# A change to a kernel

A Trainium2 kernel in raw Bass. Each change is traced through the code before it is run; then its result is given, and at the end why.

## The inputs

From the reference program:

~~~python
kernel_name = 'mk_metaformer_d1_conv_nchw128_r2_2fcd9e'
~~~

The reference program's inputs, by name, type and shape:

~~~text
x: float32 [4, 64, 32, 32]
L0_conv_offset_w: float32 [18, 64, 3, 3]
L0_conv_offset_b: float32 [18]
L0_conv_mask_w: float32 [9, 64, 3, 3]
L0_conv_mask_b: float32 [9]
L0_conv_weight: float32 [64, 64, 3, 3]
L0_conv_bn_gamma: float32 [64]
L0_conv_bn_beta: float32 [64]
L0_conv_bn_mean: float32 [64]
L0_conv_bn_var: float32 [64]
L0_ffn_sigma: float32 [16]
L0_ffn_phi: float32 [2048, 16]
L0_ffn_M_u: float32 [4, 3, 64, 64]
L0_ffn_M_phi_plus: float32 [4, 16, 64, 64]
L0_ffn_M_phi_minus: float32 [4, 16, 64, 64]
L0_ffn_log_weights: float32 [4]
L0_ffn_gumbel: float32 [4]
~~~

## The kernel

This version passes the check below. Parts that the changes do not touch are left out, as marked.

~~~python
import numpy as np
import concourse.bass as bass
from concourse import mybir
from contextlib import ExitStack
F32, F16, I32 = mybir.dt.float32, mybir.dt.float16, mybir.dt.int32
ALU, ACT, AX = mybir.AluOpType, mybir.ActivationFunctionType, mybir.AxisListType
P = 128
B, C, H, W = 4, 64, 32, 32
T = H * W
BP = B // 2
NJ = T // (2 * P)
NQ = BP * NJ
NR = 2 * NQ
BLK = 4
TAPS = 9
NOFF = 3 * TAPS
NCH = 32
ROW = 4 * C
SIDE = H + 1
IMAGE = SIDE * W + 1
PH, PW = H + 2, W + 2
K = 16
HALF = T // 2
BRANCHES = 4
HLEN = HALF + 2
HPAD = P + 2
HROW = HPAD + HALF + 2
START = 2
LN1_EPS, LN2_EPS, BN_EPS = 1e-6, 1e-5, 1e-5
U_SCALE = 32.0
PHI_SCALE = 256.0
SEGS = [(0, HALF // 8), (HALF // 8, HALF // 4), (HALF // 4, HALF // 2), (HALF // 2, HALF)]
RSQRT_SEED = float(0x5F3759DF)
TAP_HALVES = (range(0, 5), range(5, 9))
WARM_UP = 9
HOSTED_AT = ((3, 4, 5), (11, 12, 13))
ODD_TOKENS_AT, LAGS_AT, TOKENS_AT = 3, 5, 10
def metaformer_kernel(nc, x, offset_w, offset_b, mask_w, mask_b, weight, gamma, beta, mean, var,
                      sigma, phi, m_u, m_plus, m_minus, log_weights, gumbel, ident_in, grid_in, first_row_in, out):
    ctx = ExitStack()
    with ctx:
        def sb(name, shape, dt=F32):
            return ctx.enter_context(nc.sbuf_tensor(name, shape, dt))
        def sem(name):
            return ctx.enter_context(nc.semaphore(name))
        def dram(name, shape, dt=F32):
            return nc.dram_tensor(name, shape, dt, kind="Internal").ap()
        def ap(a, offset, dims):
            return bass.AP(a.tensor, offset, dims)
        table = [dram(f"corner_table{i}", [2 * IMAGE + 1, 2 * C]) for i in range(BP)]
        corners = [t for t in table]
        hankel = dram("filter_rows", [K, 4, HROW], F16)
        ident_swap = sb("ident_swap", [P, 3, P])
        ident, swap = ident_swap[:, 0, :], ident_swap[:, 1, :]
# ... lines 55 to 58 left out
        ones = sb("ones", [K, P])
# ... lines 60 to 63 left out
        bn_col = sb("bn_col", [C, 2])
# ... lines 65 to 69 left out
        pos = sb("pos", [P, BLK, TAPS, 2])
        pos_i = sb("pos_i", [P, BLK, TAPS, 2], I32)
        corner = sb("corner", [P, BLK, TAPS, 2])
        frac = sb("frac", [P, BLK, TAPS, 2])
        anti = sb("anti", [P, BLK, TAPS, 2])
        my = sb("my", [P, 2, BLK, TAPS])
        idx_f = sb("idx_f", [P, BLK, TAPS])
        idx = sb("idx", [P, 2, BLK, TAPS], I32)
        G = sb("G", [P, BLK, TAPS, ROW])
        V = sb("V", [P, 2, TAPS * C])
        vT = sb("vT", [P, 2, 5, P])
        y_chan = sb("y_chan", [P, P])
        expo = sb("expo", [P, 2, C])
        sil = sb("sil", [P, 2, C])
        cen = sb("cen", [P, 2, C])
        sq = sb("sq", [P, 2, C])
        st2 = sb("st2", [P, 6, 2])
        u_tok = sb("u_tok", [P, 2 * C])
        u_hi = sb("u_hi", [P, NQ, 2, 2, C], F16)
        u_lo = sb("u_lo", [P, NQ, 2, 2, C], F16)
        f_max = sb("f_max", [K, 4])
        f_diag = sb("f_diag", [K, K])
        sig = sb("sig", [P, 4, K])
        f_scale = sb("f_scale", [P, K])
        br = sb("br", [P, 10, BRANCHES])
        w_diag = sb("w_diag", [P, BRANCHES, 3, P])
        mu_raw = sb("mu_raw", [C, BRANCHES, 3 * C])
        mu = sb("mu", [P, 4, 3, C])
        u_conv = sb("u_conv", [P, 2, 2, 2, P])
        o_sb = sb("o_sb", [P, 2, 2 * P])
        mixed = sb("mixed", [P, 2, P])
        filt = sb("filt", [P, K * 2 * HLEN])
        filt_h = filt[:].bitcast(F16).rearrange("s (k p h c) -> s k p h c", k=K, p=2, h=2)
        mixw = sb("mixw", [P, 4, 2, K * C])
        mixw_flat = mixw[:].rearrange("c s p k -> c (s p k)")
        late = 8 * 2 * HLEN
        m_raw = filt[:, late:late + 4096].rearrange("d (r m k e) -> d r m (k e)", r=BRANCHES, m=2, k=8)
        n_pad_flat = filt[:, late + 4096:late + 4096 + BP * PH * PW]
        n_pad = n_pad_flat.rearrange("c (b y x) -> c b y x", b=BP, y=PH)
        off_ch = filt[:, late + 6408:late + 7432].rearrange("n (b s) -> n b s", b=2)
        w_raw = filt[0:C, late + 7432:late + 8008]
# ... lines 111 to 115 left out
        f_rows = filt[0:K, 2048:2048 + 2 * HROW].bitcast(F16).rearrange("k (p h c) -> k p h c", p=2, h=2)
# ... lines 117 to 120 left out
        bank = [ctx.enter_context(nc.psum_tensor(f"bank{i}", [P, 512], F32)) for i in range(8)]
        conv_ps, acc_ps = bank[0:2], bank[2:4]
        val_ps, tail_ps = bank[4:6], bank[6]
        off_bank = ((bank[7], bank[3]), (bank[2], bank[3]))
        scale_ps = bank[2]
        wts = bank[7][:, 0:2 * BLK * TAPS * 4].rearrange("s (z k t n) -> s z k t n", z=2, k=BLK, t=TAPS)
        tok_ps = [a[:, 256:256 + P] for a in acc_ps]
        y_ps, y_chan_ps = tail_ps[:, 256:256 + 2 * C], tail_ps[:, 384:384 + P]
        s_x = [sem(f"s_x{i}") for i in range(BP)]
        s_ident, s_const, s_woff, s_w, s_bn, s_phi, s_mats, s_small = (
            sem(n) for n in ("s_ident", "s_const", "s_woff", "s_w", "s_bn", "s_phi", "s_mats", "s_small"))
        ones_ready = sem("ones_ready")
        zeroed, border_stored = sem("zeroed"), sem("border_stored")
        table_stored = [[sem(f"table_stored{i}{j}") for j in range(2)] for i in range(BP)]
        x_reversed = sem("x_reversed")
        x_turned, x_copied, n_ready, n_turned, n_copied = (
            sem(n) for n in ("x_turned", "x_copied", "n_ready", "n_turned", "n_copied"))
        woff_ready, woff_turned, woff_copied = sem("woff_ready"), sem("woff_turned"), sem("woff_copied")
        w_ready, w_turned, w_copied = sem("w_ready"), sem("w_turned"), sem("w_copied")
        phi_turned, f_rows_ready, f_rows_stored = sem("phi_turned"), sem("f_rows_ready"), sem("f_rows_stored")
        diag_ready, f_scale_ready, f_scale_done = sem("diag_ready"), sem("f_scale_ready"), sem("f_scale_done")
        w_diag_ready, mats_summed, mu_summed = sem("w_diag_ready"), sem("mats_summed"), sem("mu_summed")
        mats_ready, mu_ready, uT_zeroed = sem("mats_ready"), sem("mu_ready"), sem("uT_zeroed")
        off_done, off_laid, off_turned, off_copied, mask_exp = (
# ... lines 145 to 149 left out
        val_copied, y_done, y_exp, y_used, u_ready = (
            sem(n) for n in ("val_copied", "y_done", "y_exp", "y_used", "u_ready"))
        val_turned, y_convolved, y_copied = sem("val_turned"), sem("y_convolved"), sem("y_copied")
        u_turned, u_copied = sem("u_turned"), sem("u_copied")
        filt_loaded = [sem(f"filt_loaded{k}") for k in range(K)]
        conv_done = [sem(f"conv_done{i}") for i in range(2)]
        conv_copied = [sem(f"conv_copied{i}") for i in range(2)]
        pass_mixed, mixed_copied, pass_turned = sem("pass_mixed"), sem("mixed_copied"), sem("pass_turned")
        out_copied, out_stored = sem("out_copied"), [sem(f"out_stored{i}") for i in range(2)]
        dve_step = sem("dve_step")
        pool_marks, pe_marks, dve_marks, act_marks = (sem(f"{n}_marks") for n in ("pool", "pe", "dve", "act"))
        N_SMALL = 3
        N_MATS = 5 * BRANCHES
        block = ctx.enter_context(nc.Block())
        def load_matrices(engine, i, m, branches):
            for r in branches:
                for kh in range(2):
                    engine.dma_start(m_raw[C * kh:C * kh + C, r, i, :].rearrange("d (k e) -> d k e", k=8),
                                     ap(m, (r * K + 8 * kh) * C * C, [[C, C], [C * C, 8], [1, C]])).then_inc(s_mats, 16)
        def store_image(engine, bp, b2, cy):
            engine.wait_ge(n_ready, b2 + 1 if bp == 0 else 3)
            for x1 in range(2):
                first = 1 + b2 * IMAGE + (H - 8 * NJ + 1 - cy) * W + x1
                engine.dma_start(ap(table[bp], first * 2 * C + cy * C, [[4 * C, P], [8 * W * 2 * C, NJ], [1, C]]),
                                 n_tok[:, NJ * bp:NJ * bp + NJ, b2, x1, :]).then_inc(table_stored[bp][b2], 16)
        @block.sync
        def _(sp):
            sp.dma_start(x_ch[:, 0, :], ap(x, 0, [[T, P], [1, T]])).then_inc(s_x[0], 16)
            sp.dma_start(ident_swap[:], ident_in).then_inc(s_ident, 16)
            sp.dma_start(w_off_raw[0:2 * TAPS, :], ap(offset_w, 0, [[C * TAPS, 2 * TAPS], [1, C * TAPS]])).then_inc(s_woff, 16)
            sp.dma_start(w_off_raw[2 * TAPS:NOFF, :], ap(mask_w, 0, [[C * TAPS, TAPS], [1, C * TAPS]])).then_inc(s_woff, 16)
            sp.dma_start(grid[:], grid_in).then_inc(s_const, 16)
            sp.dma_start(first_row[:], first_row_in).then_inc(s_const, 16)
            sp.dma_start(off_bias[:, 0:2 * TAPS], ap(offset_b, 0, [[0, P], [1, 2 * TAPS]])).then_inc(s_const, 16)
            sp.dma_start(off_bias[:, 2 * TAPS:NOFF], ap(mask_b, 0, [[0, P], [1, TAPS]])).then_inc(s_const, 16)
            sp.dma_start(phi_sb, ap(phi, 0, [[2 * K, P], [2 * P * K, NJ], [1, 2 * K]]).rearrange("s j (p k) -> s j p k", p=2)
                         ).then_inc(s_phi, 16)
            sp.dma_start(x_ch[:, 1, :], ap(x, 2 * C * T, [[T, P], [1, T]])).then_inc(s_x[1], 16)
            sp.wait_ge(zeroed, 1)
            for bp in range(BP):
                for first in (2 * C, 2 * C * (1 + H * W) + C):
                    sp.dma_start(ap(table[bp], first, [[IMAGE * 2 * C, 2], [2 * C, W], [1, C]]), zeros[:, 0:C]
                                 ).then_inc(border_stored, 16)
                sp.dma_start(ap(table[bp], 0, [[IMAGE * 2 * C, 3], [1, 2 * C]]), zeros[0:3, :]).then_inc(border_stored, 16)
            load_matrices(sp, 0, m_plus, range(BRANCHES))
            store_image(sp, 0, 0, 0)
            store_image(sp, 0, 1, 0)
            load_matrices(sp, 1, m_minus, range(2, BRANCHES))
            for r in range(BRANCHES):
                sp.dma_start(mu_raw[:, r, :].rearrange("d (i e) -> d i e", i=3),
                             ap(m_u, r * 3 * C * C, [[C, C], [C * C, 3], [1, C]])).then_inc(s_mats, 16)
            for b2 in range(2):
                for cy in range(2):
                    store_image(sp, 1, b2, cy)
            def load_filters(ks):
                for k in ks:
                    sp.dma_start(filt_h[:, k].rearrange("s p h c -> s (p h) c"),
                                 ap(hankel, k * 4 * HROW + HPAD - 2 - (P - 1), [[1, P], [HROW, 4], [1, HLEN]])
                                 ).then_inc(filt_loaded[k], 16)
            sp.wait_ge(f_rows_ready, 1)
            sp.dma_start(ap(hankel, 0, [[4 * HROW, K], [1, 4 * HROW]]), f_rows.rearrange("k p h c -> k (p h c)")
                         ).then_inc(f_rows_stored, 16)
            sp.wait_ge(f_rows_stored, 16)
            load_filters(range(8))
            sp.wait_ge(mats_summed, 4 * BRANCHES)
            sp.wait_ge(off_turned, 2 * BP)
            sp.wait_ge(w_ready, 2)
            load_filters(range(8, K))
        @block.gpsimd
        def _(pool):
            pool.memset(zeros[:], 0.0).then_inc(zeroed, 1)
            pool.memset(n_pad_flat, 0.0)
            pool.memset(w_off[:], 0.0).then_inc(zeroed, 1)
            pool.wait_ge(border_stored, 16 * 3 * BP)
            for bp in range(BP):
                for q in range(4 * bp, 4 * bp + 4):
                    if q:
                        pool.wait_ge(idx_ready, q + 2)
                    for k in range(BLK):
                        pool.wait_ge(v_ready[k % 2], START + 2 * q + k // 2 - 1)
                        if q == 0 and k < 2:
                            pool.wait_ge(idx_ready, k + 1)
                        if q % NJ == 0 and k < 2:
                            pool.wait_ge(table_stored[bp][k], 16 * 4)
                        for tap in range(TAPS):
                            pool.indirect_dma_start(
                                G[:, k, tap, :], None, corners[bp],
                                bass.IndirectOffsetOnAxis(ap=idx[:, q % 2, k, tap:tap + 1], axis=0)
                            ).then_inc(gathered[k], 16)
        @block.vector
        def _(dve):
            steps = [0]
            def link(ins):
                steps[0] += 1
                ins.then_inc(dve_step, 1)
                dve.wait_ge(dve_step, steps[0])
            def rsqrt(y, v, t):
                link(dve.tensor_scalar(t.bitcast(I32), v.bitcast(I32), 1, None, ALU.logical_shift_right))
                link(dve.tensor_scalar(y.bitcast(I32), t.bitcast(I32), -1.0, RSQRT_SEED, ALU.mult, ALU.add))
                for _ in range(3):
                    link(dve.scalar_tensor_tensor(t, y, -0.5, y, ALU.mult, ALU.mult))
                    link(dve.tensor_tensor(t, t, v, ALU.mult))
                    link(dve.scalar_tensor_tensor(y, t, 1.5, y, ALU.add, ALU.mult))
            for s in (*v_ready, y_used):
                dve.sem_inc(s, START)
            dve.memset(ones[:], 1.0).then_inc(ones_ready, 1)
            dve.memset(f_rows, 0.0)
            def reverse_pixels(bp):
                dve.wait_ge(s_x[bp], 16)
                dve.tensor_copy(x_rev[:, bp, :], x_ch[:, bp, ::-1]).then_inc(x_reversed, 1)
            reverse_pixels(0)
            dve.wait_ge(s_woff, 32)
            raw = w_off_raw.rearrange("o (c t) -> o t c", t=TAPS)
            dve.tensor_copy(w_off_dup[:, :, 0, :], raw)
            dve.tensor_copy(w_off_dup[:, :, 1, :], raw).then_inc(woff_ready, 1)
            def normalise_pixels(bp, b2s):
                g = 8 * len(b2s)
                images = slice(b2s[0], b2s[-1] + 1)
                at = slice(8 * b2s[0], 8 * b2s[0] + g)
                qs = slice(NJ * bp, NJ * bp + NJ)
                xs = x_tok[:, qs, :, images].rearrange("s q p b c -> s (q p) b c")
                cent = centred[:, C * 8 * b2s[0]:C * (8 * b2s[0] + g)].rearrange("s (g b c) -> s g b c", g=8, c=C)
                tmp = squared[:, C * 8 * b2s[0]:C * (8 * b2s[0] + g)].rearrange("s (g b c) -> s g b c", g=8, c=C)
                st = [stat[:, i, at].rearrange("s (g b) -> s g b", g=8) for i in range(6)]
                shape = [P, 8, len(b2s), C]
                dve.wait_ge(x_copied, 2 * (bp + 1))
                link(dve.tensor_reduce(st[0], xs, AX.X, ALU.add))
                link(dve.tensor_scalar(st[1], st[0], 1.0 / C, None, ALU.mult))
                link(dve.tensor_tensor(cent, xs, st[1].unsqueeze(3).broadcast_to(shape), ALU.subtract))
                link(dve.tensor_tensor(tmp, cent, cent, ALU.mult))
                link(dve.tensor_reduce(st[2], tmp, AX.X, ALU.add))
                link(dve.tensor_scalar(st[3], st[2], 1.0 / C, LN1_EPS, ALU.mult, ALU.add))
                rsqrt(stat[:, 4, at], stat[:, 3, at], stat[:, 5, at])
                for b2 in b2s:
                    for p in range(2):
                        last = dve.tensor_tensor(n_tok[:, qs, b2, 1 - p, :][:, ::-1],
                                                 cent.rearrange("s (q p) b c -> s q p b c", p=2)[:, :, p, b2 - b2s[0]],
                                                 st[4].rearrange("s (q p) b -> s q p b", p=2)[:, :, p, b2 - b2s[0]].unsqueeze(2).broadcast_to([P, NJ, C]),
                                                 ALU.mult)
                last.then_inc(n_ready, 1)
            def offsets(bp, b2):
                dve.wait_ge(off_turned, 2 * bp + b2 + 1)
                dst = offs[:, 4 * bp:4 * bp + 4, b2::2, :].rearrange("s (g j) p n -> s g (j p) n", g=2)
                src = off_bank[bp][b2][:, 0:256].rearrange("s (m g n) -> s g m n", m=4, g=2)
                dve.tensor_tensor(dst, grid[:].rearrange("s (g m) n -> s g m n", g=2), src[:, :, :, 0:NOFF], ALU.subtract).then_inc(off_copied, 1)
                dve.wait_ge(off_copied, 2 * bp + b2 + 1)
            def masks(bp):
                m = mask[:, 4 * bp:4 * bp + 4].rearrange("s q k t -> s (q k t)")
                dve.wait_ge(mask_exp, bp + 1)
                link(dve.tensor_scalar(m, m, 1.0, None, ALU.add))
                link(dve.reciprocal(m, m))
            def positions(q, ks=slice(0, BLK)):
                o = offs[:, q, ks, 0:2 * TAPS].rearrange("s k (t a) -> s k t a", a=2)
                n = o.shape[1]
                at, at_i, low = pos[:, ks], pos_i[:, ks], corner[:, ks]
                link(dve.tensor_scalar(at, o, 0.0, float(H + 1), ALU.max, ALU.min))
                link(dve.tensor_copy(at_i, at))
                link(dve.tensor_tensor(low, at_i, at, ALU.is_gt))
                link(dve.tensor_tensor(low, at_i, low, ALU.subtract))
                link(dve.tensor_scalar(low, low, float(H), None, ALU.min))
                dve.tensor_tensor(frac[:, ks], at, low, ALU.subtract)
                link(dve.scalar_tensor_tensor(idx_f[:, ks], low[:, :, :, 0], float(W), low[:, :, :, 1], ALU.mult, ALU.add))
                dve.tensor_tensor(idx[:, q % 2, ks], idx_f[:, ks], first_row[:, ks].unsqueeze(2).broadcast_to([P, n, TAPS]), ALU.add
                                  ).then_inc(idx_ready, 1)
            def weights(q):
                slot, mk = q % 2, mask[:, q]
                link(dve.tensor_scalar(anti[:], frac[:], -1.0, 1.0, ALU.mult, ALU.add))
                dve.scalar_tensor_tensor(anti[:, :, :, 1], corner[:, :, :, 1], 0.5, anti[:, :, :, 1], ALU.is_gt, ALU.mult)
                dve.scalar_tensor_tensor(frac[:, :, :, 1], corner[:, :, :, 1], W - 0.5, frac[:, :, :, 1], ALU.is_lt, ALU.mult)
                dve.tensor_tensor(my[:, 0], mk, anti[:, :, :, 0], ALU.mult)
                link(dve.tensor_tensor(my[:, 1], mk, frac[:, :, :, 0], ALU.mult))
                for cy in range(2):
                    dve.tensor_tensor(wts[:, slot, :, :, cy], my[:, cy], anti[:, :, :, 1], ALU.mult)
                    last = dve.tensor_tensor(wts[:, slot, :, :, 2 + cy], my[:, cy], frac[:, :, :, 1], ALU.mult)
                link(last)
            def branch_logits():
                dve.wait_ge(s_small, 16 * N_SMALL)
                link(dve.tensor_tensor(br[:, 2, :], br[:, 0, :], br[:, 1, :], ALU.add))
                link(dve.tensor_reduce(br[:, 3, 0:1], br[:, 2, :], AX.X, ALU.max))
                dve.tensor_scalar(br[:, 4, :], br[:, 2, :], br[:, 3, 0:1], None, ALU.subtract).then_inc(br_ready, 1)
                for r in range(BRANCHES):
                    dve.memset(br[:, 8, r:r + 1], float(BRANCHES - r))
            def branch_weights():
                dve.wait_ge(br_exp, 1)
                link(dve.reciprocal(br[:, 3, 2:3], br[:, 3, 1:2]))
                link(dve.tensor_scalar(br[:, 6, :], br[:, 5, :], br[:, 3, 2:3], None, ALU.mult))
                link(dve.tensor_reduce(br[:, 3, 3:4], br[:, 6, :], AX.X, ALU.max))
                link(dve.scalar_tensor_tensor(br[:, 7, :], br[:, 6, :], br[:, 3, 3:4], br[:, 8, :], ALU.is_ge, ALU.mult))
                link(dve.tensor_reduce(br[:, 3, 0:1], br[:, 7, :], AX.X, ALU.max))
                link(dve.tensor_scalar(br[:, 7, :], br[:, 7, :], br[:, 3, 0:1], None, ALU.is_equal))
                link(dve.tensor_tensor(br[:, 7, :], br[:, 7, :], br[:, 6, :], ALU.subtract))
                link(dve.tensor_tensor(br[:, 9, :], br[:, 7, :], br[:, 6, :], ALU.add))
                both = ident_swap[:, 2, :].rearrange("c (h d) -> c h d", h=2)
                for r in range(BRANCHES):
                    for v in range(3):
                        dst = w_diag[:, r, v, :].rearrange("c (h d) -> c h d", h=2)
                        if v == 0:
                            last = dve.tensor_scalar(dst, both, br[:, 9, r:r + 1], None, ALU.mult)
                            continue
                        for h in range(2):
                            sign = 1.0 if h == v - 1 else -1.0
                            last = dve.tensor_scalar(dst[:, h], both[:, h], br[:, 9, r:r + 1], sign, ALU.mult, ALU.mult)
                last.then_inc(w_diag_ready, 1)
            def spectrum_scales():
                rsqrt(sig[:, 1, :], sig[:, 0, :], sig[:, 2, :])
                link(dve.tensor_tensor(sig[:, 1, :], sig[:, 1, :], sig[:, 0, :], ALU.mult))
                rsqrt(sig[:, 3, :], sig[:, 1, :], sig[:, 2, :])
                link(dve.tensor_tensor(sig[:, 3, :], sig[:, 3, :], sig[:, 1, :], ALU.mult))
            def main_weights():
                dve.wait_ge(s_bn, 16 * 6)
                bn = bn_row[C:C + 1]
                tmp = expo[C:C + 1]
                link(dve.tensor_scalar(bn[:, 3, :], bn[:, 3, :], BN_EPS, None, ALU.add))
                rsqrt(tmp[:, 0, :], bn[:, 3, :], tmp[:, 1, :])
                link(dve.tensor_tensor(bn[:, 0, :], bn[:, 0, :], tmp[:, 0, :], ALU.mult))
                link(dve.tensor_tensor(bn[:, 2, :], bn[:, 2, :], bn[:, 0, :], ALU.mult))
                dve.tensor_tensor(w_main[C:C + 1, 4, :], bn[:, 1, :], bn[:, 2, :], ALU.subtract).then_inc(w_ready, 1)
                dve.wait_ge(s_w, 16)
                link(dve.tensor_scalar(bn_col[:, 1:2], bn_col[:, 1:2], BN_EPS, None, ALU.add))
                rsqrt(st2[0:C, 0, 0:1], bn_col[:, 1:2], st2[0:C, 1, 0:1])
                link(dve.tensor_tensor(bn_col[:, 0:1], bn_col[:, 0:1], st2[0:C, 0, 0:1], ALU.mult))
                dve.tensor_scalar(w_scaled[:].rearrange("o (t c) -> o t c", t=TAPS),
                                  w_raw.rearrange("o (c t) -> o t c", t=TAPS), bn_col[:, 0:1], None, ALU.mult
                                  ).then_inc(w_ready, 1)
            def filter_rows():
                dve.wait_ge(phi_turned, 1)
                for par in range(2):
                    last = dve.tensor_reduce(f_max[:, 2 + par:3 + par], val_ps[par][0:K, :], AX.X, ALU.max, apply_absolute_value=True)
                link(last)
                link(dve.tensor_tensor(f_max[:, 0:1], f_max[:, 2:3], f_max[:, 3:4], ALU.max))
                link(dve.tensor_scalar(f_max[:, 0:1], f_max[:, 0:1], 1e-30, 1.0 / PHI_SCALE, ALU.max, ALU.mult))
                link(dve.reciprocal(f_max[:, 1:2], f_max[:, 0:1]))
                for par in range(2):
                    row = f_rows[:, par, :, HPAD:HPAD + HALF]
                    link(dve.tensor_scalar(row[:, 0, :], val_ps[par][0:K, :], f_max[:, 1:2], None, ALU.mult))
                    last = dve.scalar_tensor_tensor(row[:, 1, :], val_ps[par][0:K, :], f_max[:, 1:2], row[:, 0, :], ALU.mult, ALU.subtract)
                last.then_inc(f_rows_ready, 1)
                link(dve.reciprocal(f_max[:, 2:3], f_max[:, 1:2]))
                dve.tensor_scalar(f_diag[:], ident[0:K, 0:K], f_max[:, 2:3], None, ALU.mult).then_inc(diag_ready, 1)
            def weigh(q, p, b2):
                k = 2 * p + b2
                dve.wait_ge(gathered[k], 16 * TAPS * (q + 1))
                g = G[:, k].rearrange("s t (n c) -> s (t n) c", c=C)
                w = wts[:, q % 2, k].rearrange("s t n -> s (t n)").unsqueeze(2).broadcast_to([P, 4 * TAPS, C])
                link(dve.tensor_tensor(g, g, w, ALU.mult))
                link(dve.tensor_tensor(G[:, k, :, 0:2 * C], G[:, k, :, 0:2 * C], G[:, k, :, 2 * C:4 * C], ALU.add))
                if b2 == 0:
                    dve.wait_ge(val_turned, START + 2 * q + p)
                dve.tensor_tensor(V[:, b2].rearrange("s (t c) -> s t c", c=C), G[:, k, :, 0:C], G[:, k, :, C:2 * C], ALU.add
                                  ).then_inc(v_ready[b2], 1)
            def activate(q, p):
                r = 2 * q + p
                x2 = x_tok[:, q, p]
                dve.wait_ge(y_exp, r + 1)
                link(dve.tensor_scalar(expo[:], expo[:], 1.0, None, ALU.add))
                link(dve.reciprocal(sil[:], expo[:]))
                dve.tensor_tensor(sil[:], y_ps.rearrange("s (b c) -> s b c", b=2), sil[:], ALU.mult).then_inc(y_used, 1)
                dve.wait_ge(y_used, START + r + 1)
                link(dve.tensor_tensor(x2, x2, sil[:], ALU.add))
            def normalise(q, p):
# ... lines 410 to 419 left out
                rsqrt(st2[:, 4, :], st2[:, 3, :], st2[:, 5, :])
                dve.wait_ge(u_turned, START + r)
                link(dve.tensor_tensor(u, cen[:],
                                       st2[:, 4, :].unsqueeze(2).broadcast_to([P, 2, C]), ALU.mult))
                link(dve.tensor_scalar(hi, u, U_SCALE, None, ALU.mult))
                dve.scalar_tensor_tensor(lo, u, U_SCALE, hi, ALU.mult, ALU.subtract).then_inc(u_ready, 1)
            def finish(q, p):
                activate(q, p)
                normalise(q, p)
            normalise_pixels(0, (0,))
            normalise_pixels(0, (1,))
            reverse_pixels(1)
            dve.wait_ge(s_const, 64)
            link(dve.tensor_tensor(grid[:], grid[:], off_bias[:].unsqueeze(1).broadcast_to([P, 8, NOFF]), ALU.subtract))
            branch_logits()
            offsets(0, 0)
            positions(0, slice(0, BLK, 2))
            branch_weights()
            offsets(0, 1)
            positions(0, slice(1, BLK, 2))
            masks(0)
            weights(0)
            positions(1)
            weights(1)
            normalise_pixels(1, (0, 1))
            weigh(0, 0, 0)
            main_weights()
            weigh(0, 0, 1)
            filter_rows()
            offsets(1, 0)
            offsets(1, 1)
            dve.wait_ge(n_ready, 3)
            dve.memset(vT[C:C + 1, :, 4, :], 1.0).then_inc(ones_ready, 1)
            weigh(0, 1, 0)
            finish(0, 0)
            weigh(0, 1, 1)
            spectrum_scales()
            dve.wait_ge(f_scale_ready, 1)
            dve.scalar_tensor_tensor(f_scale[:], scale_ps[:, 0:K], 1.0 / U_SCALE, sig[:, 3, :], ALU.mult, ALU.mult
                                     ).then_inc(f_scale_done, 1)
            dve.wait_ge(n_turned, 8)
            for b2 in range(2):
                dve.wait_ge(table_stored[1][b2], 16 * 4)
            dve.memset(uT[:, :, :, 0:1], 0.0).then_inc(uT_zeroed, 1)
            finish(0, 1)
            masks(1)
            weigh(1, 0, 0)
            weigh(1, 0, 1)
            for q in range(1, NQ):
                if q + 1 < NQ:
# ... lines 470 to 472 left out
                finish(q, 0)
                weigh(q, 1, 1)
                if q + 1 < NQ:
                    weigh(q + 1, 0, 0)
                finish(q, 1)
                if q + 1 < NQ:
                    weigh(q + 1, 0, 1)
        @block.scalar
        def _(act):
            for i, v in enumerate((sigma, log_weights, gumbel)):
                dst = sig[:, 0, :] if i == 0 else br[:, i - 1, :]
                act.dma_start(dst, ap(v, 0, [[0, P], [1, K if i == 0 else BRANCHES]])).then_inc(s_small, 16)
            act.dma_start(w_raw, ap(weight, 0, [[C * TAPS, C], [1, C * TAPS]])).then_inc(s_w, 16)
            for i, v in enumerate((gamma, var)):
                act.dma_start(bn_col[:, i:i + 1], ap(v, 0, [[1, C], [1, 1]])).then_inc(s_bn, 16)
            for i, v in enumerate((gamma, beta, mean, var)):
                act.dma_start(bn_row[C:C + 1, i, :], ap(v, 0, [[C, 1], [1, C]])).then_inc(s_bn, 16)
            for s in (u_copied, *conv_copied):
                act.sem_inc(s, START)
            act.wait_ge(ones_ready, 1)
            act.activation(f_max[:, 0:1], ones[:, 0:1], ACT.Exp)
            def copy_pixels(bp):
                for jj in range(2):
                    act.wait_ge(x_turned, 2 * bp + jj + 1)
                    act.copy(x_tok[:, 4 * bp + 2 * jj:4 * bp + 2 * jj + 2].rearrange("s q p b c -> s (q p b c)"),
                             bank[jj][:]).then_inc(x_copied, 1)
            copy_pixels(0)
# ... lines 500 to 504 left out
            def lay_out_normalised(bp, b2):
                half = slice(C * b2, C * b2 + C)
                for jj in range(2):
                    act.wait_ge(n_turned, 2 * (2 * bp + b2) + jj + 1)
                    for p in range(2):
                        last = act.copy(n_pad[half, bp, 17 - 16 * jj:33 - 16 * jj, 2 - p:2 - p + W - 1:2],
                                        bank[2 + jj][half, 256 * p:256 * p + 256].rearrange("c (y x) -> c y x", x=16))
                    last.then_inc(n_copied, 1)
            def lay_out_offsets(bp, b2):
                act.wait_ge(off_done, 2 * bp + b2 + 1)
                if bp:
                    act.wait_ge(off_turned, b2 + 1)
                act.copy(off_ch[:, b2, :], bank[b2][:]).then_inc(off_laid, 1)
            def exp_masks(bp):
                act.wait_ge(off_copied, 2 * (bp + 1))
                qs = slice(4 * bp, 4 * bp + 4)
                act.activation(mask[:, qs].rearrange("s q k t -> s (q k) t"),
                               offs[:, qs].rearrange("s q k n -> s (q k) n")[:, :, 2 * TAPS:NOFF], ACT.Exp).then_inc(mask_exp, 1)
# ... lines 523 to 526 left out
            act.wait_ge(br_ready, 1)
            act.activation(br[:, 5, :], br[:, 4, :], ACT.Exp, accum_out=br[:, 3, 1:2]).then_inc(br_exp, 1)
            lay_out_offsets(0, 1)
            exp_masks(0)
# ... lines 531 to 544 left out
            def copy_values(r):
                act.wait_ge(val_turned, START + r + 1)
                for b2 in range(2):
                    act.copy(vT[:, b2, 0:4, :], val_ps[b2][:].rearrange("k (m s) -> k m s", m=4))
                act.copy(vT[0:C, :, 4, :], tail_ps[0:C, 0:256].rearrange("k (b s) -> k b s", b=2)).then_inc(val_copied, 1)
            def copy_convolved(r):
                act.wait_ge(y_convolved, r + 1)
                act.copy(y_chan[:], y_chan_ps).then_inc(y_copied, 1)
            def exp_y(r):
                act.wait_ge(y_done, r + 1)
                act.wait_ge(y_used, START + r)
                act.activation(expo[:], y_ps.rearrange("s (b c) -> s b c", b=2), ACT.Exp, scale=-1.0).then_inc(y_exp, 1)
            def copy_tokens(r):
                q, p = divmod(r, 2)
                act.wait_ge(u_turned, START + r + 1)
                act.copy(uT[:, p, q // NJ, 1 + P * (q % NJ):1 + P * (q % NJ) + P],
                         tok_ps[(q + p) % 2]).then_inc(u_copied, 1)
# ... lines 562 to 569 left out
            copy_tokens(0)
            act.wait_ge(f_scale_done, 1)
            def copy_products(n, k):
                for b2 in range(2):
                    act.wait_ge(conv_done[b2], K * n + k + 1)
                    act.activation(u_conv[:, k % 2, b2], conv_ps[b2][:, 0:2 * P].rearrange("c (p a) -> c p a", p=2), ACT.Copy,
                                   scale=f_scale[:, k:k + 1]).then_inc(conv_copied[b2], 1)
            def store_pass(n):
                act.wait_ge(pass_turned, n + 1)
                if n >= 2:
                    act.wait_ge(out_stored[n % 2], 16 * (n // 2))
                act.copy(o_sb[:, n % 2, :].rearrange("e (a p) -> e p a", p=2),
                         acc_ps[n % 2][:, 2 * P:4 * P].rearrange("e (p a) -> e p a", p=2)).then_inc(out_copied, 1)
                act.wait_ge(out_copied, n + 1)
                act.dma_start(ap(out, (n // NJ) * 2 * C * T + 2 * P * (n % NJ), [[T, P], [1, 2 * P]]),
                              o_sb[:, n % 2, :]).then_inc(out_stored[n % 2], 16)
# ... lines 586 to 610 left out
        def _(pe):
# ... lines 612 to 614 left out
            def turn_pixels(bp):
                pe.wait_ge(x_reversed, bp + 1)
                if bp:
                    pe.wait_ge(off_laid, 2)
                for jj in range(2):
                    for j2 in range(2):
                        for p in range(2):
                            t = T - 255 - 256 * (2 * jj + j2) - p
                            last = pe.transpose(bank[jj][:, P * (2 * j2 + p):P * (2 * j2 + p) + P], x_rev[:, bp, t:t + 255:2], ident)
                    last.then_inc(x_turned, 1)
# ... lines 625 to 635 left out
            def keep_warm(n):
                for _ in range(n):
                    pe.matmul(bank[6][:, 0:3 * P], ident, ident_swap[:].rearrange("s m c -> s (m c)"), start=True, stop=True)
            def turn_normalised(bp, b2):
                pe.wait_ge(n_ready, b2 + 1 if bp == 0 else 3)
                if bp:
                    pe.wait_ge(mats_ready, 4 * BRANCHES)
                for jj in range(2):
                    for j2 in range(2):
                        for p in range(2):
                            last = pe.matmul(bank[2 + jj][C * b2:C * b2 + C, 256 * p + P * (1 - j2):256 * p + P * (1 - j2) + P],
                                             n_tok[:, NJ * bp + NJ - 1 - 2 * jj - j2, b2, 1 - p, :], ident, start=True, stop=True)
                    last.then_inc(n_turned, 1)
# ... lines 649 to 665 left out
            def turn_offsets(bp, b2):
                pe.wait_ge(off_laid, 2 * bp + b2 + 1)
                for j2 in range(2):
                    for p in range(2):
                        col = 64 * (2 * j2 + p)
                        src = 256 * (1 - p) + P * (1 - j2)
                        last = pe.matmul(off_bank[bp][b2][:, col:col + 64], off_ch[:, b2, src:src + P], fold, start=True, stop=True)
                last.then_inc(off_turned, 1)
# ... lines 674 to 683 left out
            pe.wait_ge(x_copied, 4)
            pe.wait_ge(off_copied, 2)
            for r in range(BRANCHES):
                for p in range(2):
                    for kh in range(2):
# ... lines 689 to 694 left out
                        pe.matmul(bank[b][:], w_diag[rows, r, 1 + p, :], m_raw[rows, r, 1],
                                  start=False, stop=(r == BRANCHES - 1), skip_group_check=True).then_inc(mats_summed, 1)
                if r:
                    pe.wait_ge(mu_ready, r)
                pe.matmul(bank[6][:, 0:3 * C], w_diag[0:C, r, 0, :], mu_raw[:, r, :], start=(r == 0),
                          stop=(r == BRANCHES - 1), skip_group_check=True).then_inc(mu_summed, 1)
            for b2 in range(2):
                turn_normalised(1, b2)
            for b2 in range(2):
                convolve_offsets(1, b2)
            for b2 in range(2):
                turn_offsets(1, b2)
            pe.wait_ge(w_ready, 2)
            pe.wait_ge(mu_ready, BRANCHES)
            for m in range(5):
                rows = min(P, (TAPS - 2 * m) * C)
                last = pe.transpose(bank[6][0:rows, C * m:C * m + C], w_scaled[:, P * m:P * m + rows], ident[0:C, 0:C])
            last.then_inc(w_turned, 1)
            pe.wait_ge(diag_ready, 1)
            pe.wait_ge(off_copied, 2 * BP)
            pe.matmul(scale_ps[:, 0:K], ones[:], f_diag[:], start=True, stop=True).then_inc(f_scale_ready, 1)
            def turn_values(r):
                for b2 in range(2):
                    pe.wait_ge(v_ready[b2], START + r + 1)
                pe.wait_ge(y_used, START + r)
                for b2 in range(2):
                    for m in range(4):
                        pe.transpose(val_ps[b2][:, P * m:P * m + P], V[:, b2, P * m:P * m + P], ident)
                    last = pe.transpose(tail_ps[0:C, P * b2:P * b2 + P], V[:, b2, 4 * P:4 * P + C], ident)
                last.then_inc(val_turned, 1)
            def convolve_values(r):
                pe.wait_ge(val_copied, r + 1)
                pe.sem_inc(pe_marks, 1)
                for m in range(5):
                    rows = min(P, (TAPS - 2 * m) * C + 1)
                    for b2 in range(2):
                        last = pe.matmul(y_chan_ps[C * b2:C * b2 + C, :], w_main[0:rows, m, :], vT[0:rows, b2, m, :],
                                         start=(m == 0), stop=(m == 4))
                last.then_inc(y_convolved, 1)
            def turn_convolved(r):
                pe.wait_ge(y_copied, r + 1)
                pe.transpose(y_ps, y_chan[:], ident).then_inc(y_done, 1)
            def turn_tokens(r):
                pe.wait_ge(u_ready, r + 1)
                pe.wait_ge(u_copied, START + r)
                pe.matmul(tok_ps[(r + 1) // 2 % 2], u_tok[:], swap, start=True, stop=True).then_inc(u_turned, 1)
            pe.wait_ge(w_copied, 1)
            pe.wait_ge(ones_ready, 2)
            for r in range(2):
                turn_values(r)
                convolve_values(r)
                turn_convolved(r)
            pe.wait_ge(f_scale_done, 1)
            turn_tokens(0)
            def turn_pass(n):
                pe.wait_ge(mixed_copied, n + 1)
                for p in range(2):
                    half = slice(C * p, C * p + C)
                    for b2 in range(2):
                        last = pe.matmul(acc_ps[n % 2][C * b2:C * b2 + C, 2 * P + P * p:3 * P + P * p], ident[:, half],
                                         mixed[:, b2, :], start=False, stop=False, skip_group_check=True)
                last.then_inc(pass_turned, 1)
            for n in range(NQ):
# ... lines 758 to 762 left out
                def convolve(k):
                    if n == 0:
                        pe.wait_ge(filt_loaded[k], 16)
                    for b2 in range(2):
                        pe.wait_ge(conv_copied[b2], START + K * n + k)
                        for j2 in range(j + 1):
                            if k == 0 and b2 == 0 and j2 == j:
# ... lines 770 to 779 left out
                def mix(k):
                    for b2 in range(2):
                        pe.wait_ge(conv_copied[b2], START + K * n + k + 1)
                    pe.sem_inc(pe_marks, 1)
                    for s, a0, a1 in ranges:
# ... lines 785 to 791 left out
                def add_lags():
                    pe.wait_ge(u_copied, START + 2 * n + 2)
                    pe.matmul(acc[:, 3 * P:4 * P], x_tok[:, n, 1].rearrange("s b c -> s (b c)"), swap,
                              start=False, stop=False, skip_group_check=True)
# ... lines 796 to 804 left out
                pe.wait_ge(u_ready, 2 * n + 1)
                pe.wait_ge(u_copied, START + 2 * n + 1)
                pe.matmul(acc[:, 2 * P:3 * P], x_tok[:, n, 0].rearrange("s b c -> s (b c)"), swap,
                          start=True, stop=False, skip_group_check=True)
# ... lines 809 to 832 left out
def unit_ranges(j):
    hit = [s for s, (a, b) in enumerate(SEGS) if a < P * (j + 1) and b > P * j]
    return hit[0], len(hit)
_INS = ['x', 'L0_conv_offset_w', 'L0_conv_offset_b', 'L0_conv_mask_w', 'L0_conv_mask_b', 'L0_conv_weight',
        'L0_conv_bn_gamma', 'L0_conv_bn_beta', 'L0_conv_bn_mean', 'L0_conv_bn_var', 'L0_ffn_sigma', 'L0_ffn_phi',
        'L0_ffn_M_u', 'L0_ffn_M_phi_plus', 'L0_ffn_M_phi_minus', 'L0_ffn_log_weights', 'L0_ffn_gumbel']
def constants():
    s = P - 1 - np.arange(P)
    grid = np.zeros((P, 2 * NJ, NOFF), np.float32)
    for j in range(NJ):
        for p in range(2):
            for t in range(TAPS):
                grid[:, 2 * j + p, 2 * t] = H + 1 - (8 * j + s // 16 + t // 3)
                grid[:, 2 * j + p, 2 * t + 1] = W + 1 - (2 * (s % 16) + p + t % 3)
    first = np.array([k % 2 * IMAGE for k in range(BLK)], np.float32)
    return {"ident": np.stack([np.eye(P), np.eye(P)[::-1], np.tile(np.eye(C), (2, 2))], 1).astype(np.float32), "grid": grid, "first_row": np.tile(first, (P, 1))}
def kernel(**inputs):
# ... lines 850 to 855 left out
    for name, a in [(n, inputs[n]) for n in _INS] + list(constants().items()):
        a = _np.ascontiguousarray(a)
        arrays[f"in_{name}_dram"] = a
        args.append(nc.dram_tensor(f"in_{name}_dram", a.shape, _mybir.dt.from_np(a.dtype), kind="ExternalInput").ap())
    args.append(nc.dram_tensor("out_0_dram", (B, C, H, W), _mybir.dt.float32, kind="ExternalOutput").ap())
# ... lines 861 to 864 left out
~~~

## The check

Each version is built for the chip and then run in the instruction-level simulator with its race detector on. The run must end, and the outputs must be finite and agree with the reference within bounds. A version can fail by a data race, a semaphore race, a deadlock, NaN or inf, wrong values, a read of memory that it has not written, or a refusal by the build. The simulator fills memory that was never written with NaN and refuses most reads of bytes that still belong to an earlier tile.

## Change 1, to the kernel above

~~~diff
--- before.py
+++ after.py
@@ -32,7 +32,7 @@
 SEGS = [(0, HALF // 8), (HALF // 8, HALF // 4), (HALF // 4, HALF // 2), (HALF // 2, HALF)]
 RSQRT_SEED = float(0x5F3759DF)
 TAP_HALVES = (range(0, 5), range(5, 9))
-WARM_UP = 9
+WARM_UP = 4
 HOSTED_AT = ((3, 4, 5), (11, 12, 13))
 ODD_TOKENS_AT, LAGS_AT, TOKENS_AT = 3, 5, 10
 def metaformer_kernel(nc, x, offset_w, offset_b, mask_w, mask_b, weight, gamma, beta, mean, var,
@@ -89,7 +89,8 @@
         u_lo = sb("u_lo", [P, NQ, 2, 2, C], F16)
         f_max = sb("f_max", [K, 4])
         f_diag = sb("f_diag", [K, K])
-        sig = sb("sig", [P, 4, K])
+        sig = sb("sig", [P, 3, K])
+        roots = sb("roots", [P, 3, C + K])
         f_scale = sb("f_scale", [P, K])
         br = sb("br", [P, 10, BRANCHES])
         w_diag = sb("w_diag", [P, BRANCHES, 3, P])
@@ -129,7 +130,7 @@
         s_x = [sem(f"s_x{i}") for i in range(BP)]
         s_ident, s_const, s_woff, s_w, s_bn, s_phi, s_mats, s_small = (
             sem(n) for n in ("s_ident", "s_const", "s_woff", "s_w", "s_bn", "s_phi", "s_mats", "s_small"))
-        ones_ready = sem("ones_ready")
+        ones_ready, roots_set = sem("ones_ready"), sem("roots_set")
         zeroed, border_stored = sem("zeroed"), sem("border_stored")
         table_stored = [[sem(f"table_stored{i}{j}") for j in range(2)] for i in range(BP)]
         x_reversed = sem("x_reversed")
@@ -158,7 +159,7 @@
         out_copied, out_stored = sem("out_copied"), [sem(f"out_stored{i}") for i in range(2)]
         dve_step = sem("dve_step")
         pool_marks, pe_marks, dve_marks, act_marks = (sem(f"{n}_marks") for n in ("pool", "pe", "dve", "act"))
-        N_SMALL = 3
+        N_SMALL = 2
         N_MATS = 5 * BRANCHES
         block = ctx.enter_context(nc.Block())
         def load_matrices(engine, i, m, branches):
@@ -198,6 +199,9 @@
             for r in range(BRANCHES):
                 sp.dma_start(mu_raw[:, r, :].rearrange("d (i e) -> d i e", i=3),
                              ap(m_u, r * 3 * C * C, [[C, C], [C * C, 3], [1, C]])).then_inc(s_mats, 16)
+            sp.wait_ge(f_rows_ready, 1)
+            sp.dma_start(ap(hankel, 0, [[4 * HROW, K], [1, 4 * HROW]]), f_rows.rearrange("k p h c -> k (p h c)")
+                         ).then_inc(f_rows_stored, 16)
             for b2 in range(2):
                 for cy in range(2):
                     store_image(sp, 1, b2, cy)
@@ -206,9 +210,6 @@
                     sp.dma_start(filt_h[:, k].rearrange("s p h c -> s (p h) c"),
                                  ap(hankel, k * 4 * HROW + HPAD - 2 - (P - 1), [[1, P], [HROW, 4], [1, HLEN]])
                                  ).then_inc(filt_loaded[k], 16)
-            sp.wait_ge(f_rows_ready, 1)
-            sp.dma_start(ap(hankel, 0, [[4 * HROW, K], [1, 4 * HROW]]), f_rows.rearrange("k p h c -> k (p h c)")
-                         ).then_inc(f_rows_stored, 16)
             sp.wait_ge(f_rows_stored, 16)
             load_filters(range(8))
             sp.wait_ge(mats_summed, 4 * BRANCHES)
@@ -253,6 +254,7 @@
             for s in (*v_ready, y_used):
                 dve.sem_inc(s, START)
             dve.memset(ones[:], 1.0).then_inc(ones_ready, 1)
+            dve.memset(roots[:, 0, 0:C], 1.0).then_inc(roots_set, 1)
             dve.memset(f_rows, 0.0)
             def reverse_pixels(bp):
                 dve.wait_ge(s_x[bp], 16)
@@ -350,24 +352,21 @@
                             sign = 1.0 if h == v - 1 else -1.0
                             last = dve.tensor_scalar(dst[:, h], both[:, h], br[:, 9, r:r + 1], sign, ALU.mult, ALU.mult)
                 last.then_inc(w_diag_ready, 1)
+            def inverse_roots():
+                dve.wait_ge(s_bn, 16 * 7)
+                link(dve.tensor_scalar(roots[:, 0, 0:C], roots[:, 0, 0:C], BN_EPS, None, ALU.add))
+                rsqrt(roots[:, 1], roots[:, 0], roots[:, 2])
             def spectrum_scales():
-                rsqrt(sig[:, 1, :], sig[:, 0, :], sig[:, 2, :])
-                link(dve.tensor_tensor(sig[:, 1, :], sig[:, 1, :], sig[:, 0, :], ALU.mult))
-                rsqrt(sig[:, 3, :], sig[:, 1, :], sig[:, 2, :])
-                link(dve.tensor_tensor(sig[:, 3, :], sig[:, 3, :], sig[:, 1, :], ALU.mult))
+                link(dve.tensor_tensor(sig[:, 0, :], roots[:, 1, C:C + K], roots[:, 0, C:C + K], ALU.mult))
+                rsqrt(sig[:, 2, :], sig[:, 0, :], sig[:, 1, :])
+                link(dve.tensor_tensor(sig[:, 2, :], sig[:, 2, :], sig[:, 0, :], ALU.mult))
             def main_weights():
-                dve.wait_ge(s_bn, 16 * 6)
                 bn = bn_row[C:C + 1]
-                tmp = expo[C:C + 1]
-                link(dve.tensor_scalar(bn[:, 3, :], bn[:, 3, :], BN_EPS, None, ALU.add))
-                rsqrt(tmp[:, 0, :], bn[:, 3, :], tmp[:, 1, :])
-                link(dve.tensor_tensor(bn[:, 0, :], bn[:, 0, :], tmp[:, 0, :], ALU.mult))
+                link(dve.tensor_tensor(bn[:, 0, :], bn[:, 0, :], roots[C:C + 1, 1, 0:C], ALU.mult))
                 link(dve.tensor_tensor(bn[:, 2, :], bn[:, 2, :], bn[:, 0, :], ALU.mult))
                 dve.tensor_tensor(w_main[C:C + 1, 4, :], bn[:, 1, :], bn[:, 2, :], ALU.subtract).then_inc(w_ready, 1)
                 dve.wait_ge(s_w, 16)
-                link(dve.tensor_scalar(bn_col[:, 1:2], bn_col[:, 1:2], BN_EPS, None, ALU.add))
-                rsqrt(st2[0:C, 0, 0:1], bn_col[:, 1:2], st2[0:C, 1, 0:1])
-                link(dve.tensor_tensor(bn_col[:, 0:1], bn_col[:, 0:1], st2[0:C, 0, 0:1], ALU.mult))
+                link(dve.tensor_tensor(bn_col[:, 0:1], bn_col[:, 0:1], roots[0:C, 1, 0:1], ALU.mult))
                 dve.tensor_scalar(w_scaled[:].rearrange("o (t c) -> o t c", t=TAPS),
                                   w_raw.rearrange("o (c t) -> o t c", t=TAPS), bn_col[:, 0:1], None, ALU.mult
                                   ).then_inc(w_ready, 1)
@@ -432,31 +431,31 @@
             dve.wait_ge(s_const, 64)
             link(dve.tensor_tensor(grid[:], grid[:], off_bias[:].unsqueeze(1).broadcast_to([P, 8, NOFF]), ALU.subtract))
             branch_logits()
+            dve.memset(vT[C:C + 1, :, 4, :], 1.0).then_inc(ones_ready, 1)
             offsets(0, 0)
             positions(0, slice(0, BLK, 2))
-            branch_weights()
+            filter_rows()
             offsets(0, 1)
             positions(0, slice(1, BLK, 2))
+            branch_weights()
             masks(0)
             weights(0)
+            weigh(0, 0, 0)
+            normalise_pixels(1, (0, 1))
+            weigh(0, 0, 1)
             positions(1)
             weights(1)
-            normalise_pixels(1, (0, 1))
-            weigh(0, 0, 0)
+            inverse_roots()
             main_weights()
-            weigh(0, 0, 1)
-            filter_rows()
+            weigh(0, 1, 0)
+            spectrum_scales()
+            weigh(0, 1, 1)
             offsets(1, 0)
             offsets(1, 1)
-            dve.wait_ge(n_ready, 3)
-            dve.memset(vT[C:C + 1, :, 4, :], 1.0).then_inc(ones_ready, 1)
-            weigh(0, 1, 0)
+            dve.wait_ge(f_scale_ready, 1)
+            dve.scalar_tensor_tensor(f_scale[:], scale_ps[:, 0:K], 1.0 / U_SCALE, sig[:, 2, :], ALU.mult, ALU.mult
+                                     ).then_inc(f_scale_done, 1)
             finish(0, 0)
-            weigh(0, 1, 1)
-            spectrum_scales()
-            dve.wait_ge(f_scale_ready, 1)
-            dve.scalar_tensor_tensor(f_scale[:], scale_ps[:, 0:K], 1.0 / U_SCALE, sig[:, 3, :], ALU.mult, ALU.mult
-                                     ).then_inc(f_scale_done, 1)
             dve.wait_ge(n_turned, 8)
             for b2 in range(2):
                 dve.wait_ge(table_stored[1][b2], 16 * 4)
@@ -479,14 +478,16 @@
                     weigh(q + 1, 0, 1)
         @block.scalar
         def _(act):
-            for i, v in enumerate((sigma, log_weights, gumbel)):
-                dst = sig[:, 0, :] if i == 0 else br[:, i - 1, :]
-                act.dma_start(dst, ap(v, 0, [[0, P], [1, K if i == 0 else BRANCHES]])).then_inc(s_small, 16)
+            for i, v in enumerate((log_weights, gumbel)):
+                act.dma_start(br[:, i, :], ap(v, 0, [[0, P], [1, BRANCHES]])).then_inc(s_small, 16)
             act.dma_start(w_raw, ap(weight, 0, [[C * TAPS, C], [1, C * TAPS]])).then_inc(s_w, 16)
-            for i, v in enumerate((gamma, var)):
-                act.dma_start(bn_col[:, i:i + 1], ap(v, 0, [[1, C], [1, 1]])).then_inc(s_bn, 16)
-            for i, v in enumerate((gamma, beta, mean, var)):
+            act.dma_start(roots[:, 0, C:C + K], ap(sigma, 0, [[0, P], [1, K]])).then_inc(s_bn, 16)
+            act.dma_start(bn_col[:, 0:1], ap(gamma, 0, [[1, C], [1, 1]])).then_inc(s_bn, 16)
+            for i, v in enumerate((gamma, beta, mean)):
                 act.dma_start(bn_row[C:C + 1, i, :], ap(v, 0, [[C, 1], [1, C]])).then_inc(s_bn, 16)
+            act.wait_ge(roots_set, 1)
+            act.dma_start(roots[0:C, 0, 0:1], ap(var, 0, [[1, C], [1, 1]])).then_inc(s_bn, 16)
+            act.dma_start(roots[C:C + 1, 0, 0:C], ap(var, 0, [[C, 1], [1, C]])).then_inc(s_bn, 16)
             for s in (u_copied, *conv_copied):
                 act.sem_inc(s, START)
             act.wait_ge(ones_ready, 1)
~~~

### Trace

1. Hunks in order.
 - `WARM_UP` goes 9 → 4. It is read only in lines left out, presumably by `keep_warm`, which writes bank 6.
 - `sig` shrinks to [P, 3, K]; `roots` [P, 3, 80] is new.
 - Semaphore `roots_set` is new; `N_SMALL` goes 3 → 2.
 - SP: the store of `f_rows` to `hankel` moves ahead of the four `store_image(sp, 1, ...)` calls; `load_filters` stays behind them.
 - DVE: a memset of `roots[:, 0, 0:C]`; `inverse_roots` is new; `spectrum_scales` and `main_weights` read `roots`.
 - DVE schedule: the `vT` ones memset, `filter_rows`, `branch_weights`, `normalise_pixels(1)`, the `weigh(0, ...)` calls, `offsets(1, ...)` and the `f_scale` write are all reordered.
 - ACT: sigma and both copies of var load into `roots`, counted on `s_bn`.

2. `roots` growth. `roots` takes 3·80·4 = 960 bytes per partition and `sig` gives back 64, so the net is 896 bytes. The allocations left out prevent a total, and the growth is small.

3. `s_bn` count. ACT issues sigma (1), gamma into `bn_col` (1), gamma, beta and mean into `bn_row` (3), var twice (2): 7 DMAs, 112. `dve.wait_ge(s_bn, 16 * 7)` asks for all of them, so no partial count can pass. `s_small` now has two DMAs, 32, equal to `16 * N_SMALL`. Both counts agree.

4. Is every byte of `roots[:, 0]` written before `rsqrt` reads it? Columns 0:64 get 1.0 on all partitions; columns 64:80 get sigma on all 128. Var overwrites column 0 of partitions 0–63 and columns 0:64 of partition 64. The overwrite is ordered after the memset by `act.wait_ge(roots_set, 1)`, and the memset carries that increment itself. `BN_EPS` is added to 0:64 only, so sigma stays exact. Rows 1 and 2 are written inside `rsqrt` before being read, each step linked. Partition 64 of `roots` meets partition 64 of `bn_row`, and partitions 0–63 meet `bn_col`, so the start quadrants match. Sound.

5. `spectrum_scales` arithmetic. Before: row 1 = sqrt(sigma), row 3 = its square root. Now `sig[:, 0]` = rsqrt·sigma = sqrt(sigma), `sig[:, 2]` = rsqrt of that times itself. The `f_scale` line reads `sig[:, 2, :]`. Same value.

6. SP move. Can filter loads now overwrite something live in `filt`? `load_filters(range(8))` writes words 0 to 8·2·514 = 8224; `f_rows` sits at 2048 to 3336. It waits for `f_rows_stored` 16. `filter_rows` now precedes `normalise_pixels(1, (0, 1))`, so `f_rows_ready` no longer implies that the latter is finished. The placement of scratch such as `centred` is left out. However, `store_image(sp, 1, ...)` lies in front of `load_filters` on SP and waits `n_ready` 3, which the end of that normalisation raises. That order is restored by the `n_ready` wait.

7. SP wait for `f_rows_ready` before the later stores. `filter_rows` needs `phi_turned`, whose PE lines are left out. DVE reaches it after `offsets(0, 0)`. The mats loop on PE, which needs `branch_weights` and `off_copied` 2, is printed after lines 674–683, and no phi transpose appears among the printed lines after it. A cycle there cannot be shown from what is visible; left open.

8. Now the reordered DVE schedule near the first pixel block. New order: `weigh(0, 0, 0)`, `normalise_pixels(1, (0, 1))`, `weigh(0, 0, 1)`, `positions(1)`, `weights(1)`, `inverse_roots()`, `main_weights()`, `weigh(0, 1, 0)`, `spectrum_scales()`, `weigh(0, 1, 1)`, `offsets(1, 0)`, `offsets(1, 1)`. Before, both `offsets(1, ...)` calls stood ahead of `weigh(0, 1, 0)`. Does anything that `weigh(0, 1, 0)` waits for depend on `offsets(1, ...)`?

9. `weigh(q, p, b2)` with b2 = 0 runs `dve.wait_ge(val_turned, START + 2 * q + p)`.
 - q = 0, p = 0: the value is START = 2, an initial credit.
 - q = 0, p = 1: START + 1 = 3, so one real increment is needed.
 The credit line for `val_turned` is left out, but its size is bounded: `copy_values(r)` waits `START + r + 1`, so at r = 0 the value 3 must mean that `turn_values(0)` ended. The increment must therefore come from `turn_values(0)`.

10. Where is `turn_values(0)` on PE? The printed order is: `pe.wait_ge(w_ready, 2)`, the `w_scaled` transposes, `pe.wait_ge(diag_ready, 1)`, `pe.wait_ge(off_copied, 2 * BP)`, the `scale_ps` matmul, then the definitions, `pe.wait_ge(w_copied, 1)`, `pe.wait_ge(ones_ready, 2)`, and only then `for r in range(2): turn_values(r)`. With BP = 2 the wait asks for `off_copied` ≥ 4. The architecture page of the Trainium skill gives each engine its own instruction stream and program counter, so a waiting PE stream does not reach the transposes below the wait.

11. Who raises `off_copied`? Each `offsets(bp, b2)` adds one through its `tensor_tensor(...).then_inc(off_copied, 1)`. When DVE stands at `weigh(0, 1, 0)`, only `offsets(0, 0)` and `offsets(0, 1)` have run: the value is 2. The third and fourth come from `offsets(1, 0)` and `offsets(1, 1)`, which are below `weigh(0, 1, 0)` on the same DVE stream.

12. Closing the loop: DVE at `weigh(0, 1, 0)` waits for `val_turned` 3; that needs PE past `off_copied` 4; that needs DVE past `weigh(0, 1, 0)`. No other engine's printed code raises either semaphore on this path. The cycle holds on every schedule. In the old order `offsets(1, 1)` came first, so `off_copied` was 4 before DVE waited.

13. Remaining places. The `vT` memset touches partition 64 only, while ACT copies partitions 0–63 of slice 4; `ones_ready` still reaches 2. The earlier `f_scale` write waits `f_scale_ready`, whose matmul precedes `turn_values` on PE, so it would be satisfiable if DVE ever came that far. `filter_rows` reads banks 4 and 5 before the first `weigh`, and `turn_values` waits for `v_ready`, so those banks are ordered there.

14. Weighing. The new tensors, counts and the SP move hold up as far as they show; the phi question stays open but would also end as a hang. The certain fault is the DVE/PE cycle between `val_turned` and `off_copied`, met in the first pixel block before any output is stored. The forecast is that the run stops with DVE and PE waiting on each other.

Verdict before the run: it deadlocks (chance of passing: 3 in 100).

### Result

The version deadlocked.

~~~text
DeadlockException: Deadlock detected!
simulate(): machine quiescent with 25 timeline(s) still parked — deadlock:
  core 0 I-1368: parked on SemWait { wait: SyncWait { sync_type: semaphore, id: 161, ant_name: Some("val_turned"), wait_mode: sem_ge_imm, wait_value: Some(3), wait_reg: None }, receive_overhead_ns: 7 }
  core 0 I-2661: parked on SemWait { wait: SyncWait { sync_type: semaphore, id: 161, ant_name: Some("val_turned"), wait_mode: sem_ge_imm, wait_value: Some(3), wait_reg: None }, receive_overhead_ns: 8 }
[cut]
~~~

## Trying a fix

Steps 9 to 12 found this cycle. The message's `val_turned` wait for 3 fits `weigh(0, 1, 0)` and `copy_values(0)`; `turn_values(0)` sits behind PE's `off_copied` wait for 4. The repair is to place both `offsets(1, ...)` calls before that weigh. The message is cut before any `off_copied` line.

~~~diff
--- before.py
+++ after.py
@@ -448,9 +448,9 @@
             inverse_roots()
             main_weights()
+            offsets(1, 0)
+            offsets(1, 1)
             weigh(0, 1, 0)
             spectrum_scales()
             weigh(0, 1, 1)
-            offsets(1, 0)
-            offsets(1, 1)
             dve.wait_ge(f_scale_ready, 1)
             dve.scalar_tensor_tensor(f_scale[:], scale_ps[:, 0:K], 1.0 / U_SCALE, sig[:, 2, :], ALU.mult, ALU.mult
~~~

`off_copied` reaches 4 before DVE waits for `val_turned` 3. `normalise_pixels(1, (0, 1))`, `branch_weights()` and `main_weights()` already stand ahead of the moved calls, so the printed PE waits on DVE are served. The count is unchanged. The main risk is hidden aliasing: the change sets the `vT` ones before the second normalisation and drops `dve.wait_ge(n_ready, 3)`; if its scratch lies over `vT`, values or ordering fail. Passing is somewhat more likely than not. Chance of passing: 62 in 100.

The patched version passed the check.

The run confirms that the new order ends the wait cycle with values in bounds; it was not run on a chip. The patch cures the fault. It gives up one part of the change: both `weigh(0, 1, ...)` calls no longer stand ahead of the `offsets(1, ...)` calls. The forecast's aliasing risk was a guess at left-out lines. The run showed no failure from the early `vT` ones or the dropped `n_ready` wait.

## Why change 1 failed

A wait is sound only if the increment that feeds it can be reached without passing that wait. In the passing kernel both `offsets(1, ...)` calls stood before `weigh(0, 1, 0)`, so PE's stream could move on to the value transposes before DVE waited for them.

The rule comes from the code plus the Trainium skill's big-picture page: each engine runs its own instruction stream, synchronised only by semaphores. The debugging-hangs page lists unsatisfiable semaphore waits as a cause of hangs, so a chip would hang too (not run).

The trace in hindsight. The forecast was right. Steps 9 to 12 decided it, and they hold; the patched version bears them out, since moving the two `offsets(1, ...)` calls alone let the run end.

Recounted: seven `s_bn` DMAs make 112, `roots` adds 896 bytes net, the first eight filters end at word 8224 and `f_rows` at 3336.

Step 9 inferred the left-out `val_turned` credit from `copy_values`; the message's wait value agrees with START = 2. Step 7 left the phi order open because PE lines are left out. The patched version keeps the early `filter_rows` and the moved SP store and passed, which settles that doubt.

To carry over. When calls are reordered on one engine, list for each wait the call that feeds it, then read what the feeding engine waits for ahead of that increment, and follow those waits through any further engine; an increment so needed that the first engine issues only after its own wait closes a cycle.
